# A change to a kernel

A Trainium2 kernel in raw Bass. Each change is traced through the code before it is run; then its result is given, and at the end why.

## The inputs

From the reference program:

~~~python
kernel_name = 'mk_flamingo_gated_d2_seqx_r8_8f09aa'
~~~

The reference program's inputs, by name, type and shape:

~~~text
x: float32 [1, 1024, 128]
ctx_768: float32 [1, 6404, 96]
mask_BxS_bf1: bool [1, 1024]
mask_BxS2_bf1: bool [1, 6404]
g_xattn: float32 [2]
g_ffn: float32 [2]
L0_xattn_Wq: float32 [128, 128]
L0_xattn_Wk: float32 [96, 128]
L0_xattn_Wv: float32 [96, 128]
L0_xattn_W_film_in: float32 [128, 256]
L0_xattn_b_film_in: float32 [256]
L0_xattn_W_film_out: float32 [128, 256]
L0_xattn_b_film_out: float32 [256]
L0_xattn_g_norm_in: float32 [128]
L0_xattn_b_norm_in: float32 [128]
L0_xattn_g_norm_out: float32 [128]
L0_xattn_b_norm_out: float32 [128]
L0_xattn_g_ffn: float32 [128]
L0_xattn_b_ffn: float32 [128]
L0_xattn_W1: float32 [128, 512]
L0_xattn_b1: float32 [512]
L0_xattn_W2: float32 [512, 128]
L0_xattn_b2: float32 [128]
L0_xattn_log_dt: float32 [128]
L0_xattn_A_re: float32 [128, 64]
L0_xattn_A_im: float32 [128, 64]
L0_xattn_C_re: float32 [128, 64]
L0_xattn_C_im: float32 [128, 64]
L0_xattn_D_skip: float32 [128]
L0_xattn_mod_gate: float32 []
L0_ffn_U1: float32 [128, 32]
L0_ffn_V1: float32 [32, 512]
L0_ffn_b1: float32 [512]
L0_ffn_U2: float32 [512, 32]
L0_ffn_V2: float32 [32, 128]
L0_ffn_b2: float32 [128]
L1_xattn_wq: float32 [128, 128]
L1_xattn_bq: float32 [128]
L1_xattn_wk: float32 [96, 128]
L1_xattn_bk: float32 [128]
L1_xattn_wv: float32 [96, 128]
L1_xattn_bv: float32 [128]
L1_xattn_wo: float32 [128, 128]
L1_xattn_bo: float32 [128]
L1_ffn_gate_w: float32 [128, 8]
L1_ffn_gate_b: float32 [8]
L1_ffn_w1: float32 [8, 128, 512]
L1_ffn_b1: float32 [8, 512]
L1_ffn_w2: float32 [8, 512, 128]
L1_ffn_b2: float32 [8, 128]
L1_ffn_ln_g: float32 [128]
L1_ffn_ln_b: float32 [128]
~~~

## The kernel

This version passes the check below. Parts that the changes do not touch are left out, as marked.

~~~python
import numpy as np
import concourse.bass as bass
from concourse import mybir
from contextlib import ExitStack
F32 = mybir.dt.float32
BF16 = mybir.dt.bfloat16
U8 = mybir.dt.uint8
U32 = mybir.dt.uint32
I32 = mybir.dt.int32
ALU = mybir.AluOpType
ACT = mybir.ActivationFunctionType
AX = mybir.AxisListType
P = 128
T = 1024
NT = T // P
TB = 512
NB = T // TB
D = 128
# ... lines 19 to 21 left out
GP = NG * P
# ... lines 23 to 29 left out
HID = 512
RANK = 32
E = 8
# ... lines 33 to 40 left out
LN_EPS = 1e-5
# ... lines 42 to 65 left out
def program(nc, A, whole):
    stage_sems = {}
    stage = [0]
    def S(name):
        if name not in stage_sems:
            stage_sems[name] = nc.alloc_semaphore(name=f"{name}_{stage[0]}")
        return stage_sems[name]
    def next_stage():
# ... lines 74 to 79 left out
        ln_stats.n = 0
    def sb(ctx, name, shape, dt=F32):
        return ctx.enter_context(nc.sbuf_tensor(name, shape, dt))
    SPARE[:] = [whole.enter_context(nc.semaphore("spare"))]
    V, C, M, PL = nc.vector, nc.scalar, nc.tensor, nc.gpsimd
    dchain = Chain(V, S("dve_chain"))
# ... lines 86 to 88 left out
    ps = whole.enter_context(nc.psum_tensor("ps", [P, 8, 512], F32))
# ... lines 90 to 93 left out
    share_rows = nc.dram_tensor("share_rows", [E, T], F32).ap()
    ns_lines = nc.dram_tensor("ns_lines", [LEVELS, H1 * T], BF16).ap()
    mask_line = nc.dram_tensor("mask_line", [3, GP], BF16).ap()
    ident = sb(whole, "ident", [P, P])
# ... lines 98 to 105 left out
    gt = sb(whole, "gt", [P, 4])
    stats = sb(whole, "stats", [P, NT, 6])
    mv = sb(whole, "mv", [P, NT, 2])
    vare = sb(whole, "vare", [P, NT])
    sdev = sb(whole, "sdev", [P, NT])
    rstd = sb(whole, "rstd", [P, NT])
    c_t = sb(whole, "c_t", [P, NT, D])
    q1_parts = nc.dram_tensor("q1_parts", [LEVELS, P, T], BF16).ap()
    def every_tile(row):
        return row[:, :].unsqueeze(1).to_broadcast([P, NT, D])
    def flat(tile):
        return tile[:, :, :].rearrange("p a b -> p (a b)")
    def ln_stats(src, ready, wait=True):
        for t in range(NT):
            V.bn_stats(stats[:, t, :], src[:, t, :]).then_inc(S("ln_stats"), 1)
        ln_stats.n += NT
        V.wait_ge(S("ln_stats"), ln_stats.n)
        for t in range(NT):
            last = V.bn_aggr(mv[:, t, :], stats[:, t, :])
            last.then_inc(S("ln_stats"), 1)
        ln_stats.n += NT
        V.wait_ge(S("ln_stats"), ln_stats.n)
        V.tensor_scalar(vare[:, :], mv[:, :, 1], LN_EPS, None, ALU.add).then_inc(ready, 1)
    ln_stats.n = 0
    def ln_sqrt(count, ready, done):
        C.wait_ge(ready, count)
        C.activation(sdev[:, :], vare[:, :], ACT.Sqrt).then_inc(done, 1)
    def ln_apply(dst, src, done, count, out_sem):
        V.wait_ge(done, count)
        dchain(V.reciprocal(rstd[:, :], sdev[:, :]))
        for t in range(NT):
            V.tensor_scalar(dst[:, t, :], src[:, t, :], mv[:, t, 0:1], rstd[:, t:t + 1],
                            ALU.subtract, ALU.mult).then_inc(out_sem, 1)
    def transpose_tiles(src, bank, done):
        for t in range(NT):
            last = M.transpose(ps[:, bank + t // 4, (t % 4) * P:(t % 4 + 1) * P], src[:, t, :], ident[:, :])
# ... lines 142 to 147 left out
    with ExitStack() as b1:
        xnT = flat(c_t)
# ... lines 150 to 204 left out
        with nc.Block() as block:
            @block.sync
            def _(sp):
                sp.dma_start(x_first[:, :, :], A["x"][0].rearrange("(n p) d -> p n d", p=P)).then_inc(S("x_in"), 16)
                sp.dma_start(ident[:, :], A["ident"]).then_inc(S("w_in"), 16)
# ... lines 210 to 218 left out
                sp.dma_start(dskip[:, :], A["L0_xattn_D_skip"].unsqueeze(0)).then_inc(S("s4_in"), 16)
# ... lines 220 to 265 left out
            def _(pool):
# ... lines 267 to 288 left out
                for i in range(NGROUP):
                    w, r = width(i), i % 2
                    pool.wait_ge(S("k1_h"), i + 1)
                    pchain(PL.tensor_tensor(res1[:, 0:w], k1f[:, r, 0:w], kl1[:, r, 0, 0:w], ALU.subtract))
                    pchain(PL.tensor_copy(kl1[:, r, 1, 0:w], res1[:, 0:w]))
                    PL.tensor_tensor(kl1[:, r, 2, 0:w], res1[:, 0:w], kl1[:, r, 1, 0:w], ALU.subtract)\
# ... lines 295 to 297 left out
            def _(act):
# ... lines 299 to 316 left out
                ln_sqrt(1, S("ln_var"), S("ln_sd"))
# ... lines 318 to 320 left out
                C.copy(xnT[:, :], ps[:, 0:2, :].rearrange("p a b -> p (a b)")).then_inc(S("xnT_sb"), 1)
# ... lines 322 to 327 left out
                for i in range(NGROUP):
                    w, r = width(i), i % 2
                    for n in ([0] if i == 0 else []) + ([i + 1] if i + 1 < NGROUP else []):
# ... lines 331 to 333 left out
                        C.copy(ctxT[:, n % 2, 0:width(n)], ps[0:DC, 4, 0:width(n)]).then_inc(S("ctxT_sb"), 1)
# ... lines 335 to 343 left out
                    C.copy(kl1[:, r, 0, 0:w], k1f[:, r, 0:w]).then_inc(S("k1_h"), 1)
                    C.copy(K0[:, i * GROUP:i * GROUP + w], ps[:, 5, 0:w]).then_inc(S("k0_evac"), 1)
# ... lines 346 to 348 left out
                    C.copy(V0[:, i % VSLOTS, 0:w // P, :],
# ... lines 350 to 368 left out
            def _(dve):
# ... lines 370 to 372 left out
                over_d = lambda t: t.unsqueeze(1).to_broadcast([P, KTAP, D])
                over_steps = steps[:, :].unsqueeze(2).to_broadcast([P, KTAP, D])
# ... lines 375 to 377 left out
                def phases(dst, scratch):
                    ts(table_(scratch), table_(dst), cos_turn[:, 0:1], ROUND, ALU.add, ALU.add)
                    V.scalar_tensor_tensor(table_(dst), table_(scratch), ROUND, table_(dst), ALU.subtract, ALU.subtract)\
                        .then_inc(S("phase_ready"), 1)
                def s4_rates():
# ... lines 383 to 386 left out
                    ts(a(t2), a(t1), ROUND, ROUND, ALU.add, ALU.subtract)
                    V.tensor_tensor(a(tau), a(t1), a(t2), ALU.subtract).then_inc(S("tau_ready"), 1)
                    dve.wait_ge(S("tau_ready"), 1)
                    for half in (slice(0, NS), slice(NS, 2 * NS)):
                        V.tensor_copy(rows[:, 0, half], a(rr)).then_inc(S("rate_rows"), 1)
                        V.tensor_copy(rows[:, 1, half], a(tau)).then_inc(S("rate_rows"), 1)
# ... lines 393 to 401 left out
                def s4_coefficients():
# ... lines 403 to 410 left out
                    tt(a(nr), a(nr), a(t1), ALU.subtract)
# ... lines 412 to 417 left out
                    dchain(V.reciprocal(a(den), a(den)))
# ... lines 419 to 424 left out
                    tt(a(t2), a(t2), a(z), ALU.subtract)
                    tt(a(t2), a(t2), a(den), ALU.mult)
                    for half, sign in ((slice(0, NS), 2.0), (slice(NS, 2 * NS), -2.0)):
                        ts(rows[:, 2, half], a(t1), sign, None, ALU.mult)
                        ts(rows[:, 3, half], a(t2), sign, None, ALU.mult)
                    V.tensor_copy(dt[:, :], dt[:, :]).then_inc(S("rows_ready"), 1)
                def s4_rate_tables():
# ... lines 432 to 435 left out
                    ts(work[:, 0, :], a(turnsA), ROUND, ROUND, ALU.add, ALU.subtract)
                    tt(a(turnsA), a(turnsA), work[:, 0, :], ALU.subtract)
# ... lines 438 to 469 left out
                ln_stats(x_first, S("ln_var"))
                ln_apply(xn_first, x_first, S("ln_sd"), 1, S("xn_ready"))
# ... lines 472 to 521 left out
            def _(pe):
# ... lines 523 to 526 left out
                for b in range(NB):
                    last = M.matmul(ps[:, 2 + b, :], wq0[:, :], xnT[:, b * TB:(b + 1) * TB], start=True, stop=True)
                last.then_inc(S("q_ps"), 1)
                def turn(i):
# ... lines 531 to 533 left out
                    for c in range(width(i) // P):
                        last = M.transpose(ps[0:DC, 4, c * P:(c + 1) * P], ctx_in[:, i % NR, c, :], ident[:, :])
                    last.then_inc(S("ctxT_ps"), 1)
                turn(0)
                for i in range(NGROUP):
# ... lines 539 to 552 left out
                    for c in range(w // P):
                        for bank, cols in zip(v_banks(i), (slice(0, P), slice(P, 2 * P))):
# ... lines 555 to 557 left out
                    if i == PE_AT["rates"]:
                        pe.wait_ge(S("rate_rows"), 4)
                        for k in range(2):
                            last = M.transpose(ps[:, 3, k * D:(k + 1) * D], rows[:, k, :], ident[:, :])
                        last.then_inc(S("rates_ps"), 1)
                    if i == PE_AT["coefficients"]:
                        pe.wait_ge(S("rates_ready"), 1)
                        pe.wait_ge(S("rows_ready"), 1)
                        for k in range(2, 4):
                            last = M.transpose(ps[:, 3, k * D:(k + 1) * D], rows[:, k, :], ident[:, :])
# ... lines 568 to 584 left out
    NI = H0 * NT
# ... lines 586 to 633 left out
    with ExitStack() as b2:
# ... lines 635 to 647 left out
        hidden = sb(b2, "hidden", [P, NI])
# ... lines 649 to 653 left out
        def chunk(c):
            return slice(CUTS[c], CUTS[c + 1])
# ... lines 656 to 684 left out
        with nc.Block() as block:
            @block.tensor
            def _(pe):
# ... lines 688 to 699 left out
                def turn_group(u, j):
# ... lines 701 to 709 left out
                    for c in range(4 * j, min(4 * j + 4, NG)):
                        w = min(P, G - c * P)
                        last = M.transpose(ps[0:w, turn_bank(m), (c % 4) * P:(c % 4 + 1) * P],
                                           both[:, mean_of(u), c * P:c * P + w], ident[:, :])
# ... lines 714 to 753 left out
            def _(act):
                def evac(n, g):
# ... lines 756 to 761 left out
                    C.copy(srow[:, n % SLOTS, g0:g1],
                           ps[:, b:b + -(-(g1 - g0) // 512), :].rearrange("p a b -> p (a b)")[:, 0:g1 - g0])\
                        .then_inc(S("evac"), 1)
                def exp_shift(n):
                    k = n % SLOTS
                    s = slice(k, k + 1)
# ... lines 768 to 777 left out
                def queries(n):
# ... lines 779 to 781 left out
                    rows_ = slice(DH0 * h, DH0 * (h + 1))
                    C.copy(qst[rows_, h, :], Q0[rows_, t * P:(t + 1) * P]).then_inc(S("q_placed"), 1)
                def mean_copy(u, j):
# ... lines 785 to 790 left out
                    if j == NTURN - 1:
                        full, part = n - P, G - (NG - 1) * P
                        C.copy(meanT[:, slot, 0:full], last[:, 0:full]).then_inc(S("meanT_full"), 1)
                        act.wait_ge(S("meanT_full"), u + 1)
                        done = C.copy(meanT[0:part, slot, full:n], last[0:part, full:n])
                    else:
                        done = C.copy(meanT[:, slot, 0:n], last[:, 0:n])
                    done.then_inc(S("evac") if m < IN_TAIL else S("tail_copied"), 1)
                def sums_copy(u):
                    act.wait_ge(S("summed"), (u + 1) * NTURN)
                    C.copy(c_t[:, u, :], ps[:, 7, 0:D]).then_inc(S("c_read"), 1)
# ... lines 802 to 836 left out
            def _(dve):
# ... lines 838 to 843 left out
                def pick(n, k):
# ... lines 845 to 854 left out
                    elif k % 2:
                        r = k // 2
                        dve.wait_ge(S("picked"), done)
                        if k == 1:
                            V.tensor_scalar(hidden[:, n:n + 1], cand[:, b, FEW - 1:FEW], 0.0, None, ALU.add)\
# ... lines 860 to 899 left out
                dchain(V.tensor_tensor(odd2, hidden[:, :], edges[:, :, 2], ALU.max))
                dchain(V.tensor_tensor(odd, odd2, edges[:, :, 1], ALU.is_gt))
                dchain(V.tensor_tensor(odd2, edges[:, :, 0], edges[:, :, 1], ALU.subtract))
# ... lines 903 to 945 left out
    with nc.If(l0_general > 0):
        with ExitStack() as b3:
            row = sb(b3, "row", [P, GP])
# ... lines 949 to 961 left out
            with nc.Block() as block:
                @block.gpsimd
                def _(pool):
# ... lines 965 to 968 left out
                    for h in range(H0):
                        rows_ = slice(DH0 * h, DH0 * (h + 1))
                        PL.tensor_copy(QZ[rows_, h, :], Q0[rows_, 0:T]).then_inc(S("qz"), 1)
# ... lines 972 to 981 left out
                def _(pe):
# ... lines 983 to 991 left out
                    with pe.Fori(0, H0) as h:
                        with pe.Fori(0, NT) as t:
# ... lines 994 to 997 left out
                            for j in range(NBK):
                                scores(h, i, NBK + j)
                                pe.wait_ge(S("g_kept"), i * NBK + j + 2)
                                for c in range(bank_width(j) // P):
                                    last = M.transpose(ps[:, 2 + j % 2, c * P:(c + 1) * P], pg[:, j % 2, c * P:(c + 1) * P],
                                                       ident[:, :])
# ... lines 1004 to 1013 left out
                def _(act):
                    act.sem_inc(S("g_read"), 2)
                    with act.Fori(0, NI) as i:
                        for j in range(NBK):
# ... lines 1018 to 1021 left out
                            C.copy(row[:, j * 512:j * 512 + w], ps[:, j % 2, 0:w]).then_inc(S("g_read"), 1)
# ... lines 1023 to 1032 left out
                def _(dve):
# ... lines 1034 to 1037 left out
                    with dve.Fori(0, H0) as h:
                        with dve.Fori(0, NT) as t:
# ... lines 1040 to 1044 left out
                            for r in range(TOPK // 8):
                                top = t40[:, 8 * r:8 * r + 8]
                                dchain(V.max(top, row[:, :]), before_max=True)
                                dchain(V.match_replace(row[:, :], top, row[:, :], LOWEST), before_max=True)
                            V.tensor_scalar(nmax[:, :], t40[:, 0:1], -1.0, None, ALU.mult).then_inc(S("g_max"), 1)
                            for j in range(NBK):
                                w = bank_width(j)
                                dve.wait_ge(S("g_read"), i * 2 * NBK + NBK + j + 3)
                                V.scalar_tensor_tensor(pg[:, j % 2, 0:w], row[:, j * 512:j * 512 + w], LOWEST,
# ... lines 1054 to 1060 left out
                            dchain(V.reciprocal(zinv[:, :], zinv[:, :]))
# ... lines 1062 to 1064 left out
                            dchain(V.tensor_tensor(tile, tile, junk2[:, :].unsqueeze(1), ALU.add))
# ... lines 1066 to 1070 left out
    NF = HID // P
    xn = sb(whole, "xn", [P, NT, D])
    w1 = sb(whole, "w1", [P, HID])
    w2 = sb(whole, "w2", [P, NF, D])
    b1c = sb(whole, "b1c", [P, NF])
    row6 = {n: sb(whole, "row6_" + n, [P, D]) for n in ("b2", "g_norm_out", "b_norm_out")}
    assert RANK * NF == P
    u1 = sb(whole, "u1", [P, NF, RANK])
    v1w = sb(whole, "v1w", [P, P])
    b1c7 = sb(whole, "b1c7", [P, NF])
    u2 = sb(whole, "u2", [P, NF, RANK])
# ... lines 1082 to 1085 left out
    x_sb = sb(whole, "x_sb", [P, NT, D])
# ... lines 1087 to 1118 left out
    with ExitStack() as b5:
# ... lines 1120 to 1137 left out
        with nc.Block() as block:
            @block.sync
            def _(sp):
                sp.dma_start(xn[:, :, :], xn_rows).then_inc(S("xn_in"), 16)
# ... lines 1142 to 1148 left out
                sp.dma_start(w1[:, :], A["L0_xattn_W1"]).then_inc(S("w1_in"), 16)
                sp.dma_start(w2[:, :, :], A["L0_xattn_W2"].rearrange("(f p) d -> p f d", p=P)).then_inc(S("ffn_in"), 16)
# ... lines 1151 to 1156 left out
                for f in range(NF):
                    four = slice(RANK * f, RANK * (f + 1))
# ... lines 1159 to 1167 left out
                sp.dma_start(x_sb[:, :, :], A["x"][0].rearrange("(n p) d -> p n d", p=P)).then_inc(S("ffn_in"), 16)
# ... lines 1169 to 1171 left out
                sp.wait_ge(S("ffn_in"), 16 * (6 + 9 + 3 * (NF - 1)))
            @block.tensor
            def _(pe):
# ... lines 1175 to 1177 left out
                for part in range(2):
                    for half in range(2):
                        bank = ps[:, 2 + 2 * part + half, :]
                        if half == 0:
# ... lines 1182 to 1186 left out
                        last = M.matmul(bank, dft[:, FK1 + part, :], taps[:, 4 * half:4 * half + 4, :],
# ... lines 1188 to 1201 left out
                for half in range(2):
                    pe.wait_ge(S("xf_ready"), 4 * half + 4)
                    for part in range(2):
                        last = M.matmul(ps[:, SPECX_BANK[half] + part, :], dft[:, FX + part, :],
                                        xf[:, 4 * half:4 * half + 4, :], start=True, stop=True)
# ... lines 1207 to 1209 left out
                for f in range(NF):
                    last = M.matmul(ps[:, 6, f:f + 1], w1[:, f * P:(f + 1) * P], gbf[:, 1:2], start=True, stop=True)
# ... lines 1212 to 1214 left out
                for n, m in enumerate(reversed(range(NT))):
                    for k, table in enumerate((IFS, IFI, IFN)):
                        pe.wait_ge(S("prod_ready"), 3 * n + k + 1)
                        for half in range(2):
                            lo_, hi_ = max(m, 4 * half), 4 * half + 4
# ... lines 1220 to 1222 left out
                            last = M.matmul(ps[:, half, (lo_ - 4 * half) * D:(hi_ - 4 * half) * D],
                                            dft[:, table, :], prod[:, n % 2, k, lo_ - m:hi_ - m, :],
                                            start=not started[half], stop=end, skip_group_check=True)
                            started[half] = True
                    last.then_inc(S("prod_used"), 1)
            @block.scalar
            def _(act):
# ... lines 1230 to 1233 left out
                C.copy(cT5[:, :], flat(ps[:, 0:2, :])).then_inc(S("cT5_ready"), 1)
                ln_sqrt(1, S("ln_in_var"), S("ln_in_sd"))
# ... lines 1236 to 1243 left out
                for part in range(2):
                    act.wait_ge(S("spec_k_ps"), part + 1)
                    C.copy(spec_k[:, part, :, :].rearrange("p b c -> p (b c)"), flat(ps[:, 2 + 2 * part:4 + 2 * part, :]))\
                        .then_inc(S("spec_k_ready"), 1)
                for half in range(2):
                    act.wait_ge(S("spec_x_ps"), half + 1)
                    C.copy(spec_x[:, :, 4 * half:4 * half + 4, :].rearrange("p a b c -> p a (b c)"),
                           ps[:, SPECX_BANK[half]:SPECX_BANK[half] + 2, :]).then_inc(S("spec_x_ready"), 1)
                act.wait_ge(S("b1_ps"), 1)
                C.activation(w1[:, :], w1[:, :], ACT.Identity, scale=gbf[:, 0:1]).then_inc(S("w1_scaled"), 1)
                ln_sqrt(1, S("ln_f_var"), S("ln_f_sd"))
            @block.gpsimd
            def _(pool):
                pool.wait_ge(S("spec_k_ready"), 2)
                PL.tensor_tensor(dif_k[:, :, :], spec_k[:, 1, :, :], spec_k[:, 0, :, :], ALU.subtract).then_inc(S("k_sums"), 1)
                PL.tensor_tensor(sum_k[:, :, :], spec_k[:, 1, :, :], spec_k[:, 0, :, :], ALU.add).then_inc(S("k_sums"), 1)
            @block.vector
            def _(dve):
# ... lines 1262 to 1265 left out
                ln_stats(xn, S("ln_in_var"))
# ... lines 1267 to 1277 left out
                dchain(V.reciprocal(rstd[:, :], sdev[:, :]))
                for t in range(NT + 2):
# ... lines 1280 to 1283 left out
                    if 1 <= t <= NT:
                        dve.wait_ge(S("film_read"), t)
                        V.scalar_tensor_tensor(xf[:, t - 1, :], xn[:, t - 1, :], mv[:, t - 1, 0:1], film[:, t - 1, 0, :],
                                               ALU.subtract, ALU.mult).then_inc(S("xf_scaled"), 1)
                    if t >= 2:
                        dve.wait_ge(S("xf_scaled"), t - 1)
                        V.scalar_tensor_tensor(xf[:, t - 2, :], xf[:, t - 2, :], rstd[:, t - 2:t - 1], film[:, t - 2, 1, :],
                                               ALU.mult, ALU.add).then_inc(S("xf_ready"), 1)
                dve.wait_ge(S("film_read"), NT)
                dchain(V.tensor_tensor(film[:, :, 3, :], film[:, :, 3, :], w(xn), ALU.add))
                dve.wait_ge(S("k_sums"), 2)
                for r, m in enumerate(reversed(range(NT))):
# ... lines 1296 to 1303 left out
                    for k, (xs, ks) in enumerate(factors):
                        V.tensor_tensor(prod[:, r % 2, k, 0:n, :], xs, ks.unsqueeze(1).to_broadcast([P, n, D]), ALU.mult)\
                            .then_inc(S("prod_ready"), 1)
                dve.wait_ge(S("b1_ps"), 1)
                dchain(V.tensor_tensor(b1c[:, :], b1c[:, :], ps[:, 6, 0:NF], ALU.add))
# ... lines 1309 to 1311 left out
                ln_stats(xt, S("ln_f_var"))
                ln_apply(xf, xt, S("ln_f_sd"), 1, S("xl_ready"))
        with nc.Block() as block:
# ... lines 1315 to 1318 left out
            def _(act):
                act.wait_ge(S("xfT_ps"), 1)
                C.copy(wT[:, :], flat(ps[:, 0:2, :])).then_inc(S("wT_ready"), 1)
# ... lines 1322 to 1324 left out
    def load_query_lines(sp, queries_in):
        for par in range(2):
            r0 = 64 * par + ROW1
            sp.dma_start(Q1v[r0:r0 + LEVELS, :, par, :],
                         mask_line[1, 0:T].unsqueeze(0).unsqueeze(0).to_broadcast([LEVELS, H1 // 2, T])).then_inc(queries_in, 16)
            sp.dma_start(Q1v[r0 + LEVELS:r0 + LEVELS + 1, :, par, :],
                         mask_line[2:3, 0:T].unsqueeze(1).to_broadcast([1, H1 // 2, T])).then_inc(queries_in, 16)
# ... lines 1332 to 1337 left out
    with ExitStack() as b6:
        hid = sb(b6, "hid", [P, NB, NF, TB])
        yo = sb(b6, "yo", [P, NT, D])
        with nc.Block() as block:
            @block.tensor
            def _(pe):
                for tb in range(NB):
                    for f in range(NF):
                        if tb:
                            pe.wait_ge(S("hid6"), (tb - 1) * NF + f + 1)
                        M.matmul(ps[:, f, :], w1[:, f * P:(f + 1) * P], wT[:, tb * TB:(tb + 1) * TB],
                                 start=True, stop=True).then_inc(S("hid6_ps"), 1)
                for t in range(NT):
                    pe.wait_ge(S("hid6"), (t // 4 + 1) * NF)
                    for f in range(NF):
                        last = M.matmul(ps[:, 4 + t // 4, (t % 4) * P:(t % 4 + 1) * P],
                                        hid[:, t // 4, f, (t % 4) * P:(t % 4 + 1) * P], w2[:, f, :],
                                        start=f == 0, stop=f == NF - 1)
                last.then_inc(S("out6_ps"), 1)
                pe.wait_ge(S("xn6"), NT)
                transpose_tiles(xn, 0, S("xn6T_ps"))
            @block.scalar
            def _(act):
                C.activation(gt[:, :], gates[:, :], ACT.Tanh).then_inc(S("gt_ready"), 1)
                for u in range(NB * NF):
                    act.wait_ge(S("hid6_ps"), u + 1)
                    C.activation(hid[:, u // NF, u % NF, :], ps[:, u % NF, :], ACT.Gelu,
                                 bias=b1c[:, u % NF:u % NF + 1]).then_inc(S("hid6"), 1)
                ln_sqrt(1, S("ln_o_var"), S("ln_o_sd"))
                ln_sqrt(1, S("ln_x1_var"), S("ln_x1_sd"))
                act.wait_ge(S("xn6T_ps"), 1)
                C.copy(wT[:, :], flat(ps[:, 0:2, :])).then_inc(S("wT6"), 1)
            @block.vector
            def _(dve):
                w = lambda t: t[:, :, :]
                dchain(V.tensor_tensor(w(xt), w(xt), every_tile(row6["b2"]), ALU.add))
                dve.wait_ge(S("gt_ready"), 1)
                for n in ("g_norm_out", "b_norm_out"):
                    dchain(V.tensor_scalar(row6[n][:, :], row6[n][:, :], gt[:, 0:1], None, ALU.mult))
                dchain(V.tensor_tensor(w(x_sb), w(x_sb), every_tile(row6["b_norm_out"]), ALU.add))
                dve.wait_ge(S("out6_ps"), 1)
                dchain(V.tensor_tensor(w(xt), ps[:, 4:6, :].rearrange("p a (b d) -> p (a b) d", d=D), w(xt), ALU.add))
                ln_stats(xt, S("ln_o_var"))
                ln_apply(yo, xt, S("ln_o_sd"), 1, S("yo_ready"))
                dve.wait_ge(S("yo_ready"), NT)
                dchain(V.tensor_tensor(w(yo), w(yo), every_tile(row6["g_norm_out"]), ALU.mult))
                dchain(V.tensor_tensor(w(x_sb), w(x_sb), w(yo), ALU.add))
                ln_stats(x_sb, S("ln_x1_var"))
                ln_apply(xn, x_sb, S("ln_x1_sd"), 1, S("xn6"))
    with ExitStack() as b7:
        lowT = sb(b7, "lowT", [P, T])
        lowT2 = sb(b7, "lowT2", [P, T])
        hid = sb(b7, "hid7", [P, NB, NF, TB])
# ... lines 1391 to 1399 left out
        with nc.Block() as block:
# ... lines 1401 to 1409 left out
            def _(pe):
                for tb in range(NB):
                    last = M.matmul(ps[:, 6 + tb, :], u1[:, :, :].rearrange("p f r -> p (f r)"), wT[:, tb * TB:(tb + 1) * TB], start=True, stop=True)
                last.then_inc(S("low_ps"), 1)
                pe.wait_ge(S("low_sb"), 1)
                for tb in range(NB):
                    for f in range(NF):
                        if tb:
                            pe.wait_ge(S("hid7"), (tb - 1) * NF + f + 1)
                        four = slice(RANK * f, RANK * (f + 1))
                        M.matmul(ps[:, f, :], v1w[four, :], lowT[four, tb * TB:(tb + 1) * TB],
                                 start=True, stop=True, tile_position=(RANK * f, 0)).then_inc(S("hid7_ps"), 1)
                for tb in range(NB):
                    pe.wait_ge(S("hid7"), (tb + 1) * NF)
                    for f in range(NF):
                        last = M.matmul(ps[RANK * f:RANK * (f + 1), 6 + tb, :], u2[:, f, :], hid[:, tb, f, :],
# ... lines 1426 to 1433 left out
                transpose_tiles(xn, 0, S("xn7T_ps"))
                pe.wait_ge(S("wT7"), 1)
                for tb in range(NB):
                    last = M.matmul(ps[:, 2 + tb, :], wq1[:, :], wT[:, tb * TB:(tb + 1) * TB], start=True, stop=True)
                last.then_inc(S("q1_ps"), 1)
                pe.wait_ge(S("bound_ready"), 1)
                M.matmul(ps[0:1, 6, 0:P], bound[:, :], ident[:, :], start=True, stop=True).then_inc(S("bound_ps"), 1)
                pe.wait_ge(S("qsel_in"), 16)
                for j in range(H1 // 2):
                    four = slice(32 * (j // 2), 32 * (j // 2 + 1))
# ... lines 1444 to 1446 left out
                    for lv in range(LEVELS):
                        pe.wait_ge(S("q1_split"), lv + 1)
                        for tb in range(NB):
                            last = M.matmul(ps[:, 2 * (j % QP) + tb, :], qsel[four, j % 2, lv, :],
                                            ql[four, lv, tb * TB:(tb + 1) * TB], start=lv == 0, stop=lv == LEVELS - 1,
# ... lines 1452 to 1457 left out
            def _(act):
                act.wait_ge(S("low_ps"), 1)
                C.copy(lowT[:, :], flat(ps[:, 6:8, :])).then_inc(S("low_sb"), 1)
                for u in range(NB * NF):
                    act.wait_ge(S("hid7_ps"), u + 1)
                    C.activation(hid[:, u // NF, u % NF, :], ps[:, u % NF, :], ACT.Gelu_apprx_tanh,
                                 bias=b1c7[:, u % NF:u % NF + 1]).then_inc(S("hid7"), 1)
                act.wait_ge(S("low_ps"), 2)
                C.copy(lowT2[:, :], flat(ps[:, 6:8, :])).then_inc(S("low_sb"), 1)
                ln_sqrt(1, S("ln_x2_var"), S("ln_x2_sd"))
                act.wait_ge(S("xn7T_ps"), 1)
                C.copy(wT[:, :], flat(ps[:, 0:2, :])).then_inc(S("wT7"), 1)
                act.wait_ge(S("q1_ps"), 1)
                act.wait_ge(S("bq1s"), 1)
                C.activation(qs[:, :], flat(ps[:, 2:4, :]), ACT.Identity, bias=bq1s[:, 0:1], scale=SC1).then_inc(S("q1_sb"), 1)
                act.wait_ge(S("qline_in"), 16)
                half = slice(0, P // 2)
                for j in range(H1 // 2):
                    act.wait_ge(S("q1_turned"), j + 1)
                    C.activation(Q1[half, 2 * j, :], flat(ps[half, 2 * (j % QP):2 * (j % QP) + 2, :]), ACT.Identity,
                                 bias=qline[half, 0:1]).then_inc(S("q1_low"), 1)
            @block.vector
            def _(dve):
                w = lambda t: t[:, :, :]
                V.tensor_scalar(bq1s[:, :], bq1[:, :], SC1, None, ALU.mult).then_inc(S("bq1s"), 1)
                dchain(V.tensor_scalar(b2r[:, :], b2r[:, :], gt[:, 2:3], None, ALU.mult))
                dchain(V.tensor_tensor(w(x_sb), w(x_sb), every_tile(b2r), ALU.add))
                dve.wait_ge(S("out7_ps"), 1)
                dchain(V.scalar_tensor_tensor(flat(x_sb), ps[:, 4:6, :].rearrange("p a b -> p (a b)"), gt[:, 2:3], flat(x_sb), ALU.mult, ALU.add))
                ln_stats(x_sb, S("ln_x2_var"))
                ln_apply(xn, x_sb, S("ln_x2_sd"), 1, S("xn7"))
# ... lines 1489 to 1494 left out
                dchain(V.tensor_tensor(qs[:, :], qs[:, :], ql[:, 0, :], ALU.subtract))
                V.tensor_copy(ql[:, 1, :], qs[:, :]).then_inc(S("q1_split"), 1)
                dve.wait_ge(S("q1_split"), 2)
                V.tensor_tensor(ql[:, 2, :], qs[:, :], ql[:, 1, :], ALU.subtract).then_inc(S("q1_split"), 1)
                dve.wait_ge(S("qline_in"), 16)
                half = slice(P // 2, P)
                for j in range(H1 // 2):
                    dve.wait_ge(S("q1_turned"), j + 1)
                    V.tensor_scalar(Q1[half, 2 * j + 1, :], flat(ps[half, 2 * (j % QP):2 * (j % QP) + 2, :]),
                                    qline[half, 0:1], None, ALU.add).then_inc(S("q1_high"), 1)
# ... lines 1505 to 1510 left out
    with nc.If(l1_general > 0):
        with ExitStack() as b7g:
# ... lines 1513 to 1521 left out
            with nc.Block() as block:
# ... lines 1523 to 1553 left out
                def _(pe):
                    pe.wait_ge(S("g1_first"), 16 * (16 + 2 * (8 + KIN + VIN)))
                    for half in range(2):
                        if half:
                            pe.wait_ge(S("g1_late"), 16 * 2 * (KIN + VIN))
                        with pe.Fori(0, HALF) as i:
                            n = i + half * HALF
# ... lines 1561 to 1570 left out
                    M.transpose(ps[:, 7, 0:P], nshift[:, :], ident[:, :]).then_inc(S("nsT_ps"), 1)
                @block.scalar
                def _(act):
                    act.wait_ge(S("nsT_ps"), 1)
                    C.copy(nsT[:, :], ps[:, 7, 0:P]).then_inc(S("nsT_sb"), 1)
                @block.vector
                def _(dve):
# ... lines 1578 to 1590 left out
                    gchain(V.tensor_tensor(nsR[:, :], nsT[:, :], nsl[:, 0, :], ALU.subtract))
                    gchain(V.tensor_copy(nsl[:, 1, :], nsR[:, :]))
                    V.tensor_tensor(nsl[:, 2, :], nsR[:, :], nsl[:, 1, :], ALU.subtract).then_inc(S("nsl_ready"), 1)
    next_stage()
    with ExitStack() as b8:
# ... lines 1596 to 1600 left out
        NPASS = NQ * NB
        NTILE = 4 * REGULAR + 1
        NSUM = REGULAR + 1
        ex1 = sb(b8, "ex1", [P, NHELD * NBANK, TB])
        power = sb(b8, "power", [P, 2 * BATCH, TB])
        score, whole_, part = (sb(b8, name, [P, TB]) for name in ("score", "whole_part", "part"))
# ... lines 1607 to 1630 left out
        with nc.Block() as block:
# ... lines 1632 to 1635 left out
            def _(sp):
                for quad in range(2, NQ):
                    sp.wait_ge(S("scored1"), (quad - 1) * NB * NU)
                    sp.wait_ge(S("summed1"), (quad - 1) * NB * NSUM)
                    load_quad(sp, quad, S(f"k1_in{quad % 2}"), S(f"v1_in{quad % 2}"))
            @block.tensor
            def _(pe):
                def score_tile(w, out, col, g, hh):
                    quad, tb = divmod(w, NB)
                    rows_ = slice(64 * (hh % 2), 64 * (hh % 2) + ROWS1)
                    keys = slice(g * P, (g + 1) * P) if g < FULL1 else slice(g * P, g * P + LEFT)
                    return M.matmul(out, K1[rows_, quad % 2, hh // 2, keys], Q1[rows_, 4 * quad + hh, tb * TB:(tb + 1) * TB],
                                    start=True, stop=True, tile_position=(64 * (hh % 2), col))
                def scores(w, u):
                    quad, tb = divmod(w, NB)
                    if quad >= 2 and tb == 0 and u == 0:
# ... lines 1652 to 1667 left out
                def values(w, g):
                    quad = w // NB
                    if g == 0:
                        if quad >= 2 and w % NB == 0:
# ... lines 1672 to 1674 left out
                    for j in range(4):
# ... lines 1676 to 1679 left out
                        else:
                            left = slice(LEFT * j, LEFT * (j + 1))
# ... lines 1682 to 1684 left out
                def own_values(w, b):
                    quad = w // NB
# ... lines 1687 to 1719 left out
            def _(dve):
                def read_sums(w):
                    quad, tb = divmod(w, NB)
                    dve.wait_ge(S("power_used"), (w + 1) * BATCHES)
                    dve.wait_ge(S("summed1"), (w + 1) * NSUM)
                    for j in range(4):
                        V.tensor_copy(o1[32 * j:32 * j + VW, quad, tb * TB:(tb + 1) * TB],
                                      ps[32 * j:32 * j + VW, 6 + w % 2, :]).then_inc(S("o1_read"), 1)
                def power_of_two(w, i):
# ... lines 1729 to 1736 left out
                    dchain(V.scalar_tensor_tensor(part[:, :], whole_[:, :], ROUND2, score[:, :], ALU.subtract, ALU.subtract))
# ... lines 1738 to 1740 left out
                    bits = whole_[:, :].bitcast(I32)
                    dchain(V.tensor_scalar(bits, bits, 23, None, ALU.logical_shift_left))
                    if m // BATCH >= 2:
                        dve.wait_ge(S("power_used"), m // BATCH - 1)
                    V.scalar_tensor_tensor(power[:, m % (2 * BATCH), :], poly[:, :], POWER[0], whole_[:, :], ALU.add, ALU.mult)\
                        .then_inc(S("powered"), 1)
                dve.wait_ge(S("o1_zero"), 1)
                for w in range(NPASS):
                    if w:
                        read_sums(w - 1)
                    for i in range(NOWN):
                        power_of_two(w, i)
                read_sums(NPASS - 1)
    q1s.close()
    k1s.close()
    moe = ExitStack()
    gw = sb(moe, "gw", [P, E])
# ... lines 1758 to 1763 stand in the diff
    row10 = {n: sb(moe, "row10_" + n, [P, D]) for n in ("ln_g", "ln_b")}
    with ExitStack() as b9:
        wo = sb(b9, "wo", [P, D])
        bo = sb(b9, "bo", [P, D])
        rs = sb(b9, "rs", [P, NT, H1])
        on = sb(b9, "on", [P, NT, H1, DH1])
        onT = sb(b9, "onT", [P, T])
        with nc.Block() as block:
            @block.sync
            def _(sp):
                sp.dma_start(wo[:, :], A["L1_xattn_wo"]).then_inc(S("b9_in"), 16)
                sp.dma_start(bo[:, :], A["L1_xattn_bo"].partition_broadcast(P)).then_inc(S("b9_in"), 16)
                sp.dma_start(gw[:, :], A["L1_ffn_gate_w"]).then_inc(S("moe_in"), 16)
                sp.dma_start(gb[:, :], A["L1_ffn_gate_b"].partition_broadcast(P)).then_inc(S("moe_in"), 16)
                sp.dma_start(experts[:, :], A["steps"][0:E].partition_broadcast(P)).then_inc(S("moe_in"), 16)
                sp.dma_start(b2e[:, :], A["L1_ffn_b2"]).then_inc(S("moe_in"), 16)
                for e in range(E):
                    sp.dma_start(b1c[:, e, :], A["L1_ffn_b1"][e].rearrange("(f p) -> p f", p=P),
# ... lines 1782 to 1791 stand in the diff
                    for quad in range(NQ):
                        last = M.transpose(ps[:, t, quad * P:(quad + 1) * P], o1[:, quad, t * P:(t + 1) * P], ident[:, :])
                    last.then_inc(S("o1T_ps"), 1)
                pe.wait_ge(S("on_ready"), NT)
                for t in range(NT):
                    last = M.transpose(ps[:, t // 4, (t % 4) * P:(t % 4 + 1) * P],
                                       on[:, t, :, :].rearrange("p h v -> p (h v)"), ident[:, :])
                last.then_inc(S("onT_ps"), 1)
                pe.wait_ge(S("onT"), 1)
                pe.wait_ge(S("b9_in"), 32)
                for t in range(NT):
                    last = M.matmul(ps[:, 4 + t // 4, (t % 4) * P:(t % 4 + 1) * P], onT[:, t * P:(t + 1) * P], wo[:, :],
                                    start=True, stop=True)
                last.then_inc(S("out9_ps"), 1)
                pe.wait_ge(S("xn9"), NT)
                transpose_tiles(xn, 0, S("xn9T_ps"))
            @block.scalar
            def _(act):
                act.wait_ge(S("onT_ps"), 1)
                C.copy(onT[:, :], flat(ps[:, 0:2, :])).then_inc(S("onT"), 1)
                ln_sqrt(1, S("ln_x3_var"), S("ln_x3_sd"))
                act.wait_ge(S("xn9T_ps"), 1)
                C.copy(wT[:, :], flat(ps[:, 0:2, :])).then_inc(S("wT9"), 1)
            @block.vector
            def _(dve):
                for t in range(NT):
                    dve.wait_ge(S("o1T_ps"), t + 1)
                    rows_ = ps[:, t, :].rearrange("p (h v) -> p h v", v=32)
                    dchain(V.reciprocal(rs[:, t, :], rows_[:, :, DH1]))
                    V.tensor_tensor(on[:, t, :, :], rows_[:, :, 0:DH1],
                                    rs[:, t, :].unsqueeze(2).to_broadcast([P, H1, DH1]), ALU.mult).then_inc(S("on_ready"), 1)
                w = lambda t: t[:, :, :]
                dve.wait_ge(S("b9_in"), 32)
                dchain(V.tensor_scalar(bo[:, :], bo[:, :], gt[:, 1:2], None, ALU.mult))
                dchain(V.tensor_tensor(w(x_sb), w(x_sb), every_tile(bo), ALU.add))
                dve.wait_ge(S("out9_ps"), 1)
                dchain(V.scalar_tensor_tensor(flat(x_sb), ps[:, 4:6, :].rearrange("p a b -> p (a b)"), gt[:, 1:2], flat(x_sb), ALU.mult, ALU.add))
                ln_stats(x_sb, S("ln_x3_var"))
                ln_apply(xn, x_sb, S("ln_x3_sd"), 1, S("xn9"))
    next_stage()
    with ExitStack() as b10:
        lg, lw = sb(b10, "lg", [P, NT, E]), sb(b10, "lw", [P, NT, E])
        t8 = sb(b10, "t8", [P, NT, 8])
        i8 = sb(b10, "i8", [P, NT, 8], U32)
        i8f = sb(b10, "i8f", [P, NT, 2])
        keep, keep2 = sb(b10, "keep", [P, NT, E]), sb(b10, "keep2", [P, NT, E])
        pr = sb(b10, "pr", [P, NT, E])
        psum_ = sb(b10, "psm", [P, NT])
        pT = sb(b10, "pT", [E, T])
        shares = sb(b10, "shares", [P, E, T])
# ... lines 1842 to 1849 stand in the diff
                sp.wait_ge(S("pT_ready"), 1)
                sp.dma_start(share_rows, pT[:, :]).then_inc(S("share_out"), 16)
# ... lines 1852 to 1860 stand in the diff
                    last = M.matmul(ps[:, 0, t * E:(t + 1) * E], wT[:, t * P:(t + 1) * P], gw[:, :], start=True, stop=True)
# ... lines 1862 to 1867 stand in the diff
                        elif f == 0:
                            pe.wait_ge(S("logits_read"), 1)
                        M.matmul(ps[:, f, :], w1[:, e, f * P:(f + 1) * P], wT[:, tb * TB:(tb + 1) * TB],
                                 start=True, stop=True).then_inc(S("hidm_ps"), 1)
                hidden(0)
                pe.wait_ge(S("pr_ready"), 1)
# ... lines 1874 to 1895 stand in the diff
                C.activation(pr[:, :, :], lw[:, :, :], ACT.Exp).then_inc(S("pr_exp"), 1)
                act.wait_ge(S("pT_ps"), 1)
                C.copy(pT[:, :], flat(ps[0:E, 4:6, :])).then_inc(S("pT_ready"), 1)
                for j in range(NJ):
                    e, tb = divmod(j, NB)
                    for f in range(NF):
                        act.wait_ge(S("hidm_ps"), j * NF + f + 1)
# ... lines 1903 to 1911 stand in the diff
                over_e = lambda t: t.unsqueeze(2).to_broadcast([P, NT, E])
                dve.wait_ge(S("logits_ps"), 1)
                dchain(V.tensor_tensor(w(lg), ps[:, 0, 0:NT * E].rearrange("p (t e) -> p t e", e=E),
                                       gb[:, :].unsqueeze(1).to_broadcast([P, NT, E]), ALU.add))
                V.tensor_scalar(w(lg), w(lg), float(1 / 0.9), None, ALU.mult).then_inc(S("logits_read"), 1)
                dve.wait_ge(S("logits_read"), 1)
                for t in range(NT):
                    V.max(t8[:, t, :], lg[:, t, :]).then_inc(S("t8"), 1)
                dve.wait_ge(S("t8"), NT)
                V.tensor_tensor(w(lw), w(lg), over_e(t8[:, :, 0]), ALU.subtract).then_inc(S("lw_ready"), 1)
                for t in range(NT):
                    V.max_index(i8[:, t, :], t8[:, t, :], lg[:, t, :]).then_inc(S("i8"), 1)
                dve.wait_ge(S("i8"), NT)
                dchain(V.tensor_copy(w(i8f), i8[:, :, 0:2]))
                each = experts[:, :].unsqueeze(1).to_broadcast([P, NT, E])
                dchain(V.tensor_tensor(w(keep), each, over_e(i8f[:, :, 0]), ALU.is_equal))
                dchain(V.tensor_tensor(w(keep2), each, over_e(i8f[:, :, 1]), ALU.is_equal))
                dchain(V.tensor_tensor(w(keep), w(keep), w(keep2), ALU.add))
                dve.wait_ge(S("pr_exp"), 1)
                dchain(V.tensor_tensor(w(pr), w(pr), w(keep), ALU.mult))
# ... lines 1932 to 1937 stand in the diff
                    dve.wait_ge(S("hidm"), (j + 1) * NF)
                    if j >= 2:
# ... lines 1940 to 1955 stand in the diff
def constants():
    n = 2 * P
    om = 2 * np.pi * (np.arange(P) + 0.5) / n
    j = np.arange(P)
    fx = np.exp(-1j * np.outer(j, om))
    fk1 = np.exp(-1j * np.outer(P - 1 + j, om))
    fk0 = np.exp(-1j * np.outer(j - 1, om))
    fk0[0] = 0
    inv = np.exp(1j * np.outer(om, P - 1 + j)) / P
    dft = np.stack([fx.real, fx.imag, fk0.real, fk0.imag, fk1.real, fk1.imag, inv.real - inv.imag, -inv.real, -inv.imag], axis=1)
    row1, levels = 6 * DH1, (0, 0, 0, 1, 1, 2)
    qsel = np.zeros((P, 2, LEVELS, P), np.float32)
    qline = np.zeros(P, np.float32)
    for a in range(2):
        qline[64 * a + row1 + LEVELS] = 1
        for r, lv in enumerate(levels):
            for d in range(DH1):
# ... lines 1973 to 1975 left out
    return {"qsel": qsel.reshape(P, -1), "qline": qline, "ident": np.eye(P, dtype=np.float32), "steps": np.arange(KTAP, dtype=np.float32),
# ... lines 1977 to 1994 left out
~~~

## The check

Each version is built for the chip and then run in the instruction-level simulator with its race detector on. The run must end, and the outputs must be finite and agree with the reference within bounds. A version can fail by a data race, a semaphore race, a deadlock, NaN or inf, wrong values, a read of memory that it has not written, or a refusal by the build. The simulator fills memory that was never written with NaN and refuses most reads of bytes that still belong to an earlier tile. The race detector takes semaphore waits and drains, with what follows from them, as order. Queue order serves between TensorE's matmuls and transposes, except in the row-tile case below; on another engine it does not order a compute instruction's write after an earlier compute instruction's read, whatever the distance. It also counts as data races, when nothing orders them, two engines on one PSUM bank and 32-partition quadrant, reads included; two matmuls from different row tiles of one tiling mode into one bank and quadrant; and two Pool instructions in which different Q7 cores both read or both write the same 16 partitions, the cores being counted from each operand's start partition. A wait on an engine's compute instruction covers its earlier compute instructions. Most reads of SBUF or PSUM bytes last written under another tensor's name are refused, padding included.

## Change 1, to the kernel above

~~~diff
--- before.py
+++ after.py
@@ -1758,6 +1758,7 @@
     gb = sb(moe, "gb", [P, E])
     w1 = sb(moe, "w1m", [P, E, HID])
     w2 = sb(moe, "w2m", [P, E, NF, D])
+    w1_first, w1_rest, w2_first, w2_rest = (moe.enter_context(nc.semaphore(n)) for n in ("w1_first", "w1_rest", "w2_first", "w2_rest"))
     b1c = sb(moe, "b1m", [P, E, NF])
     b2e = sb(moe, "b2m", [E, D])
     experts = sb(moe, "experts", [P, E])
@@ -1782,10 +1783,11 @@
                                  allow_slow_non_contiguous=True).then_inc(S("moe_in"), 16)
                 for n, tile in row10.items():
                     sp.dma_start(tile[:, :], A["L1_ffn_" + n].partition_broadcast(P)).then_inc(S("moe_in"), 16)
-                sp.dma_start(w1[:, :, :], A["L1_ffn_w1"].rearrange("e d f -> d e f")).then_inc(S("moe_in"), 16)
-                sp.dma_start(w2[:, :, :, :].rearrange("p e f d -> p (e f) d"),
-                             A["L1_ffn_w2"].rearrange("e (f p) d -> p (e f) d", p=P)).then_inc(S("moe_in"), 16)
-                sp.wait_ge(S("moe_in"), 16 * (4 + E + 2 + 2))
+                for experts_, in_w1, in_w2 in ((slice(0, 1), w1_first, w2_first), (slice(1, E), w1_rest, w2_rest)):
+                    sp.dma_start(w1[:, experts_, :], A["L1_ffn_w1"][experts_].rearrange("e d f -> d e f")).then_inc(in_w1, 16)
+                    sp.dma_start(w2[:, experts_, :, :].rearrange("p e f d -> p (e f) d"),
+                                 A["L1_ffn_w2"][experts_].rearrange("e (f p) d -> p (e f) d", p=P)).then_inc(in_w2, 16)
+                sp.wait_ge(S("moe_in"), 16 * (4 + E + 2))
             @block.tensor
             def _(pe):
                 for t in range(NT):
@@ -1842,8 +1844,8 @@
         hid = sb(b10, "hidm", [P, 2, NF, TB])
         hidp = sb(b10, "hidp", [P, 2, NF, TB])
         oT = sb(b10, "oT", [P, T])
-        oo = sb(b10, "oo", [P, NT, D])
         NJ = E * NB
+        HT = NT // NB
         with nc.Block() as block:
             @block.sync
             def _(sp):
@@ -1852,9 +1854,11 @@
                 sp.wait_ge(S("share_out"), 16)
                 for e in range(E):
                     sp.dma_start(shares[:, e, :], share_rows[e, :].partition_broadcast(P)).then_inc(S(f"share_in{e}"), 16)
-                sp.wait_ge(S("x4_ready"), 1)
-                sp.dma_start(A["out"][0].rearrange("(n p) d -> p n d", p=P), x_sb[:, :, :]).then_inc(S("stored"), 16)
-                sp.wait_ge(S("stored"), 16)
+                for tb in range(NB):
+                    sp.wait_ge(S("x4_ready"), tb + 1)
+                    sp.dma_start(A["out"][0, tb * TB:(tb + 1) * TB, :].rearrange("(n p) d -> p n d", p=P),
+                                 x_sb[:, tb * HT:(tb + 1) * HT, :]).then_inc(S("stored"), 16)
+                sp.wait_ge(S("stored"), 16 * NB)
             @block.tensor
             def _(pe):
                 for t in range(NT):
@@ -1862,6 +1866,8 @@
                 last.then_inc(S("logits_ps"), 1)
                 def hidden(j):
                     e, tb = divmod(j, NB)
+                    if tb == 0 and e < 2:
+                        pe.wait_ge(w1_rest if e else w1_first, 16)
                     for f in range(NF):
                         if j:
                             pe.wait_ge(S("hidm"), (j - 1) * NF + f + 1)
@@ -1874,22 +1880,26 @@
                 for t in range(NT):
                     last = M.transpose(ps[0:E, 4 + t // 4, (t % 4) * P:(t % 4 + 1) * P], pr[:, t, :], ident[:, :])
                 last.then_inc(S("pT_ps"), 1)
+                hidden(1)
+                pe.wait_ge(S("pT_ready"), 1)
+                for tb in range(NB):
+                    M.matmul(ps[:, 6 + tb, :], b2e[:, :], pT[:, tb * TB:(tb + 1) * TB], start=True, stop=False)
+                def rows_back(tb):
+                    pe.wait_ge(S("oT"), tb + 1)
+                    for t in range(HT):
+                        last = M.transpose(ps[:, 4 + tb, t * P:(t + 1) * P], oT[:, tb * TB + t * P:tb * TB + (t + 1) * P], ident[:, :])
+                    last.then_inc(S("oo_ps"), 1)
                 for j in range(NJ):
                     e, tb = divmod(j, NB)
-                    if j + 1 < NJ:
+                    if 1 < j + 1 < NJ:
                         hidden(j + 1)
                     pe.wait_ge(S("hidp"), j + 1)
                     for f in range(NF):
-                        M.matmul(ps[:, 6 + tb, :], w2[:, e, f, :], hidp[:, j % 2, f, :], start=e == 0 and f == 0, stop=False)\
+                        if j == NJ - 1 and f == NF - 1:
+                            rows_back(0)
+                        M.matmul(ps[:, 6 + tb, :], w2[:, e, f, :], hidp[:, j % 2, f, :], start=False, stop=e == E - 1 and f == NF - 1)\
                             .then_inc(S("outm"), 1)
-                pe.wait_ge(S("pT_ready"), 1)
-                for tb in range(NB):
-                    last = M.matmul(ps[:, 6 + tb, :], b2e[:, :], pT[:, tb * TB:(tb + 1) * TB], start=False, stop=True)
-                last.then_inc(S("oT_ps"), 1)
-                pe.wait_ge(S("oT"), 1)
-                for t in range(NT):
-                    last = M.transpose(ps[:, 4 + t // 4, (t % 4) * P:(t % 4 + 1) * P], oT[:, t * P:(t + 1) * P], ident[:, :])
-                last.then_inc(S("oo_ps"), 1)
+                rows_back(1)
             @block.scalar
             def _(act):
                 act.wait_ge(S("lw_ready"), 1)
@@ -1903,9 +1913,11 @@
                         if j >= 2:
                             act.wait_ge(S("hidp"), j - 1)
                         C.activation(hid[:, j % 2, f, :], ps[:, f, :], ACT.Gelu, bias=b1c[:, e, f:f + 1]).then_inc(S("hidm"), 1)
-                act.wait_ge(S("oT_ps"), 1)
-                C.copy(oT[:, :], flat(ps[:, 6:8, :])).then_inc(S("oT"), 1)
-                ln_sqrt(1, S("ln_m_var"), S("ln_m_sd"))
+                for tb in range(NB):
+                    act.wait_ge(S("outm"), (NJ - NB + tb + 1) * NF)
+                    C.copy(oT[:, tb * TB:(tb + 1) * TB], ps[:, 6 + tb, :]).then_inc(S("oT"), 1)
+                    act.wait_ge(S("ln_m_var"), tb + 1)
+                    C.activation(sdev[:, tb * HT:(tb + 1) * HT], vare[:, tb * HT:(tb + 1) * HT], ACT.Sqrt).then_inc(S("ln_m_sd"), 1)
             @block.vector
             def _(dve):
                 w = lambda t: t[:, :, :]
@@ -1932,6 +1944,9 @@
                 dchain(V.reduce_sum(psum_[:, :], w(pr), AX.X))
                 dchain(V.reciprocal(psum_[:, :], psum_[:, :]))
                 V.tensor_tensor(w(pr), w(pr), over_e(psum_[:, :]), ALU.mult).then_inc(S("pr_ready"), 1)
+                for n in ("ln_g", "ln_b"):
+                    dchain(V.tensor_scalar(row10[n][:, :], row10[n][:, :], gt[:, 3:4], None, ALU.mult))
+                dchain(V.tensor_tensor(w(x_sb), w(x_sb), every_tile(row10["ln_b"]), ALU.add))
                 for j in range(NJ):
                     e, tb = divmod(j, NB)
                     dve.wait_ge(S(f"share_in{e}"), 16)
@@ -1940,16 +1955,26 @@
                         dve.wait_ge(S("outm"), (j - 1) * NF)
                     V.tensor_tensor(hidp[:, j % 2, :, :], hid[:, j % 2, :, :],
                                     shares[:, e, tb * TB:(tb + 1) * TB].unsqueeze(1).to_broadcast([P, NF, TB]), ALU.mult).then_inc(S("hidp"), 1)
-                for n in ("ln_g", "ln_b"):
-                    dchain(V.tensor_scalar(row10[n][:, :], row10[n][:, :], gt[:, 3:4], None, ALU.mult))
-                dchain(V.tensor_tensor(w(x_sb), w(x_sb), every_tile(row10["ln_b"]), ALU.add))
-                dve.wait_ge(S("oo_ps"), 1)
-                dchain(V.tensor_copy(w(oo), ps[:, 4:6, :].rearrange("p a (b d) -> p (a b) d", d=D)))
-                ln_stats(oo, S("ln_m_var"))
-                ln_apply(xn, oo, S("ln_m_sd"), 1, S("xn10"))
-                dve.wait_ge(S("xn10"), NT)
-                dchain(V.tensor_tensor(w(xn), w(xn), every_tile(row10["ln_g"]), ALU.mult))
-                V.tensor_tensor(w(x_sb), w(x_sb), w(xn), ALU.add).then_inc(S("x4_ready"), 1)
+                for tb in range(NB):
+                    half = slice(tb * HT, (tb + 1) * HT)
+                    row = lambda n: row10[n][:, :].unsqueeze(1).to_broadcast([P, HT, D])
+                    dve.wait_ge(S("oo_ps"), tb + 1)
+                    rows_ = ps[:, 4 + tb, :].rearrange("p (t d) -> p t d", d=D)
+                    for t in range(HT):
+                        V.bn_stats(stats[:, tb * HT + t, :], rows_[:, t, :]).then_inc(S("stats_m"), 1)
+                    dve.wait_ge(S("stats_m"), (tb + 1) * HT)
+                    for t in range(tb * HT, (tb + 1) * HT):
+                        V.bn_aggr(mv[:, t, :], stats[:, t, :]).then_inc(S("mv_m"), 1)
+                    dve.wait_ge(S("mv_m"), (tb + 1) * HT)
+                    V.tensor_scalar(vare[:, half], mv[:, half, 1], LN_EPS, None, ALU.add).then_inc(S("ln_m_var"), 1)
+                    dve.wait_ge(S("ln_m_sd"), tb + 1)
+                    dchain(V.reciprocal(rstd[:, half], sdev[:, half]))
+                    for t in range(HT):
+                        V.tensor_scalar(xn[:, tb * HT + t, :], rows_[:, t, :], mv[:, tb * HT + t, 0:1],
+                                        rstd[:, tb * HT + t:tb * HT + t + 1], ALU.subtract, ALU.mult).then_inc(S("xn10"), 1)
+                    dve.wait_ge(S("xn10"), (tb + 1) * HT)
+                    dchain(V.tensor_tensor(xn[:, half, :], xn[:, half, :], row("ln_g"), ALU.mult))
+                    V.tensor_tensor(x_sb[:, half, :], x_sb[:, half, :], xn[:, half, :], ALU.add).then_inc(S("x4_ready"), 1)
     next_stage()
     moe.close()
     oq.close()
~~~

### Trace

1. The diff, hunk by hunk:
   - Four semaphores are added: `w1_first`, `w1_rest`, `w2_first`, `w2_rest`.
   - b9 sync: the w1/w2 loads become expert 0 and experts 1..7, each on its own semaphore. The `moe_in` wait loses the last `+ 2`.
   - b10 tiles: `oo` goes and HT = 4.
   - b10 sync: the store runs in two halves of x_sb on `x4_ready`.
   - PE `hidden`: waits on the w1 semaphores.
   - PE: `hidden(1)` and the bias matmuls into banks 6, 7 move forward, and `rows_back` fills banks 4, 5.
   - ACT: per-half copy of oT and per-half Sqrt.
   - DVE: the row10/x_sb work moves before the expert loop, and the tail runs by halves out of PSUM.

2. `moe_in` count. gw, gb, experts and b2e make 4, b1c makes E = 8, row10 makes 2. The wait for 16 * (4 + E + 2) = 224 equals the increments left on it, so the small loads still end before the sync program of b9 ends. The wait that also covered w1 and w2 has gone with the `+ 2`. The ordering for those two tiles is now meant to come from the new semaphores.

3. w1. `hidden(0)` has e=0, tb=0 and waits `w1_first` for 16. `hidden(1)` has tb=1 and is behind that wait on the same engine. `hidden(2)` has e=1, tb=0 and waits `w1_rest` for 16, so experts 1..7 have landed. `hidden(4)` and later ones, up to `hidden(15)`, follow it on PE. Each semaphore has one DMA, so its count cannot be filled by another load. w1 is covered.

4. w2. Which line waits for `w2_first` or `w2_rest`? The writes are the DMAs into `w2[:, experts_, :, :]` with `.then_inc(in_w2, 16)`. The reads are `M.matmul(ps[:, 6 + tb, :], w2[:, e, f, :], hidp[:, j % 2, f, :], ...)`.
   - At j=0 the PE lines before the read are `hidden(1)`, the `pT_ready` wait and `pe.wait_ge(S("hidp"), 1)`.
   - At j=2 they are `hidden(3)` and `hidp` for 3.
   - At j=15 there is `hidp` for 16.
   None names a w2 semaphore.

5. Can another engine carry that order? The DVE waits before `hidp` are `share_in{e}`, `hidm`, `outm` and its routing waits. ACT waits on `lw_ready`, `pT_ps`, `hidm_ps` and `hidp`. The b10 sync program waits on `pT_ready`, `share_out` and `x4_ready`. With the diff's hunks filled in, the b10 PE, ACT, DVE and sync programs show no w2 wait.

6. Does `w1_rest` cover `w2_first`, issued before it on the same sync queue? The Trainium skill's DMA page says that DMAs on one engine or queue are not ordered by that placement, and that only the full completion increment proves landing. It also gives completion as not FIFO per issuing engine. The `w2_rest` load is even issued after `w1_rest`, so no w1 wait could stand for it. The end of b9 orders the engines' programs, but its last sync wait is `moe_in`. The body of `next_stage` is partly left out. It takes no argument naming these four semaphores, and they are created directly, outside `S`. A drain of SP does not prove that these DMAs landed. Thus no w2 wait stands between the write of w2[:, 0] and the j=0 matmuls, and the write of w2[:, 1:8] has no order against those from j=2.

7. PSUM accumulation. The bias matmuls start banks 6 and 7 with start=True before any w2 matmul, and all the later ones have start=False. The last of bank 6 is j=14, f=3 and of bank 7 is j=15, f=3, both with stop=True. The Trainium skill's PSUM page ties the clear to the bank and quadrants of that matmul, so the groups in 6 and 7 do not disturb each other. b2e and pT are ready through `moe_in` and `pT_ready`.

8. Could PE stop at `hidden(1)`? `pT_ps` is signalled before it, so ACT makes pT and goes on to the gelus of j=0, giving `hidm` 1..4, which `hidden(1)` needs. It proceeds.

9. `rows_back(0)` stands inside j=15 before f=3 and waits `oT` for 1. ACT waits `outm` for (16 - 2 + 0 + 1) * 4 = 60, reached at j=14, f=3. The wait has no need of j=15. `rows_back(1)` comes after `outm` 64 and `oT` 2. Bank 4 is written while ACT may read bank 7, and bank 5 while DVE reads bank 4, so the banks are separate. The old pT contents of 4 and 5 were read before `pT_ready`.

10. DVE tail. For tb=0, `stats_m` reaches 4, `mv_m` 4, `ln_m_var` 1, `ln_m_sd` 1, `xn10` 4. For tb=1 they reach 8, 8, 2, 2, 8. ACT reads `vare[:, 0:4]` then `vare[:, 4:8]`, each after its increment. PSUM is the only PSUM tensor input of bn_stats and tensor_scalar, and outputs are in SBUF. Each half of x_sb is stored after `x4_ready` tb + 1, and the halves are disjoint. Moved row10 work has its loads behind `moe_in`.

11. Weighing. Allocation, counts and the tail show no fault. The missing order on w2 is structural and holds on every schedule: the detector sees a DMA write and TensorE reads of the same bytes with no semaphore between. Both w2 loads are issued well before, in b9, so a read of unwritten bytes is less likely as first symptom. The forecast is a data race on `w2m`.

Verdict before the run: it fails with a data race (chance of passing: 4 in 100).

### Result

The version failed with a data race.

~~~text
RaceCondition: Single-core race (core 0)
READ(w2m) without proper synchronization with prior op WRITE(w2m) that updates w2_rest to 16, but this READ only waited on w2_rest >= 0 since its last clear or decrement (21 increments before that are not counted).
Prior Instruction I-18542 :  SP DMACopy out=[dt.float32@w2m_set+512:[[4096, 128], [128, 28], [1, 128]]] in=[dt.float32@in_L1_ffn_w2_set+65536:[[512, 32], [16384, 28], [1, 512]]] queue=qSPDynamicHW mode=Copy oob_is_err=True cce_op=AluOpType.bypass single_packet=False dst_dge_shape=(262144, 4, 512, 28, 1048576, 32, 0, 1) ant_dge_precooked=False  update:S[w2_rest]+=16
Current Instruction I-18799 :  PE Matmult wait:S[hidp_4]>=3 out=[dt.float32@ps_set+3072:[[4096, 128], [1, 512]]] in=[dt.float32@hidp_set:[[4096, 128], [1, 512]], dt.float32@w2m_set+512:[[4096, 128], [1, 128]]] start_tensor_calc=False stop_tensor_calc=False tile_size=(128, 128) tile_position=(0, 0)  update:S[outm_4]++1
~~~

## Trying a fix

Step 4 found this. The load of `w2[:, 1:8]` (`w2m_set+512`, `w2_rest` to 16) races with the j=2, f=0 matmul waiting only for `hidp_4>=3`. PE needs a wait before each load's first read. `w2_first` gets the same at j=0.

~~~diff
--- before.py
+++ after.py
@@ -1894,4 +1894,6 @@
                     if 1 < j + 1 < NJ:
                         hidden(j + 1)
+                    if tb == 0 and e < 2:
+                        pe.wait_ge(w2_rest if e else w2_first, 16)
                     pe.wait_ge(S("hidp"), j + 1)
                     for f in range(NF):
~~~

At j=0 PE waits for `w2_first` and at j=2 for `w2_rest`, before the first read of each load's bytes; later matmuls follow on the same engine. Each semaphore has one load of 16, and both loads are issued in the earlier block without waiting for these matmuls, so no deadlock is added. No tile or PSUM write changes. What remains is a second fault hidden in the split tail, or one in left-out lines; the recount of its semaphores shows none. Chance of passing: 92 in 100.

The patched version passed the check.

The run confirms that order on both w2 loads closes the reported race, and that no deadlock or second fault follows in the simulator; the patched version was not run on a chip. The patch cures the fault. It gives up nothing of the change: the split loads stay, and expert 0's matmuls may begin before the weights of experts 1..7 have landed. By PE's waits on the load semaphores alone, only the second `w2` load may land after all of expert 0's matmuls, because `hidden(2)` waits for `w1_rest` before the `w2` matmuls of j = 1. The `w2_first` wait was not run apart from the other, so its need is not proven by a run.

## Why change 1 failed

The deciding rule is in the message: the READ "only waited on w2_rest >= 0". The Trainium skill's DMA page agrees that the order an author has is the full completion increment. Before the change, w2 was counted on `moe_in`, and SP waited for 16 * (4 + E + 2 + 2) = 256, all its increments.

Whether a chip reads stale weights is open. The same page says that a semaphore increment lands after every earlier write of its SDMA engine, and DVE waits on `share_in1`, issued later from SP, before `hidp` 3. That may cover the load in practice, but the engine shares are not printed. Not run.

The trace in hindsight. The forecast of the trace was right, and steps 4 to 6 decided it. Step 9 has false words: "Bank 4 is written while ACT may read bank 7". ACT reads bank 7 only after `outm` 64, which comes from f = 3 of j = 15, issued after `rows_back(0)`; those transposes are then done. Step 5 lists the sync waits without `stored` and the ACT waits without `outm` and `ln_m_var`, none of which is a w2 wait, and steps 5 and 6 do not weigh the strongly ordered increments behind `share_in`. Step 6 leans on left-out lines of `next_stage`. The failing result settles the `w2_rest` doubt. It names no `w2_first` pair, although PE issues the reads of j = 0 before the reported one, so a missing order for expert 0 at j = 0 is unconfirmed; the patched version waits for both, and its pass does not tell whether the first wait was needed.

To carry over. When a change moves loads off a shared semaphore onto new ones and lowers the old wait, look for a wait on each new semaphore that is ordered before the first read of its bytes, on the reading engine or on one that it then waits for; a wait on a sibling load issued before it does not count.
